# A change to a kernel

A Trainium2 kernel in raw Bass. Each change is traced through the code before it is run; then its result is given, and at the end why.

## The inputs

The reference program's inputs, by name, type and shape:

~~~text
x: float32 [1354, 256]
adj: float32 [1354, 1354]
L0_gnn_W: float32 [256, 256]
L0_gnn_a: float32 [512, 1]
L0_gnn_wtrans: float32 [512, 256]
L0_ffn_ln_scale: float32 [256]
L0_ffn_ln_bias: float32 [256]
L0_ffn_shared_in_w: float32 [1024, 256]
L0_ffn_shared_out_w: float32 [256, 512]
L0_ffn_shared_out_b: float32 [256]
L0_ffn_expert_in_w: float32 [1024, 256]
L0_ffn_expert_out_weight: float32 [8, 256, 512]
L0_ffn_expert_out_bias: float32 [8, 256]
L0_ffn_group_gate_w: float32 [2, 256]
L0_ffn_expert_gate_w: float32 [8, 256]
L0_ffn_group_bias: float32 [2]
L0_ffn_expert_bias: float32 [8]
~~~

## The kernel

This version passes the check below. Parts that the changes do not touch are left out, as marked.

~~~python
from contextlib import ExitStack
import concourse.bass as bass
from concourse import mybir
P = 128
F32 = mybir.dt.float32
F16 = mybir.dt.float16
BF16 = mybir.dt.bfloat16
ALU = mybir.AluOpType
# ... lines 9 to 15 stand in the diff
X_SCALE = 2.0 ** 5
W_SCALE = 2.0 ** 8
V_SCALE = 2.0 ** 6
P_LOG_SCALE = 9.010913347279288
H_SCALE = 2.0 ** 4
CNT_SCALE = 2.0 ** 6
PREP_STEPS = 9
TAIL_STEPS = 7
GATE_STEPS = 10
def gnn_moe_kernel(nc, x, adj, gat_w, gat_a, wtrans, ln_pair, sh_in, sh_out, sh_out_b,
                   ex_in, ex_out, ex_out_b, group_gate, expert_gate, group_bias, expert_bias, out):
    N, C = x.shape
    T = -(-N // P)
    NP = T * P
    LAST = N - (T - 1) * P
    KC = C // P
    H = sh_out.shape[0]
    KH = H // P
    E = ex_out.shape[1]
# ... lines 35 to 46 stand in the diff
    NORM_PARTS = [(0, 2), (2, 6), (6, 8), (8, T)]
    assert C == 256 and KH == 4 and E == 8 and T == 11 and LAST > 64
    with ExitStack() as ctx:
        def sb(name, shape, dt=F32):
            return ctx.enter_context(nc.sbuf_tensor(name, shape, dt))
        def sem(name):
            return ctx.enter_context(nc.semaphore(name))
        xall = sb("xall", [P, T, C])
        ramp = sb("ramp", [P, T, P])
        s_row = sb("s_row", [P, NP])
        v_hi = sb("v_hi", [P, T, 2, VW + 1], F16)
        v_lo = sb("v_lo", [P, T, 2, C], F16)
        t_row = sb("t_row", [P, NP])
        st_col = sb("st_col", [P, T, 2])
# ... lines 61 to 63 left out
        so_lo = sb("so_lo", [P, KH, C], F16)
        ew = sb("ew", [P, 2, KH, E * C], F16)
        gates = sb("gates", [P, KC, G + E])
# ... lines 67 to 84 stand in the diff
        earlier = sb("earlier", [P, E, E])
        adj_sb = sb("adj_sb", [P, N])
        madj = sb("madj", [P, NP], BF16)
        ttr_out = sb("ttr_out", [P, N], BF16)
        stat = sb("stat", [P, 16])
        mcol = sb("mcol", [P, 2, P], BF16)
        mrow = sb("mrow", [P, 2, P], BF16)
# ... lines 92 to 95 left out
        p_hi, p_lo = (p_parts[:, h * part_size:(h + 1) * part_size].rearrange("p (u s n) -> p u s n", u=NU, s=2)
                      for h in range(2))
        tail_sb = sb("tail_sb", [P, 4, C])
        new, elu, x1, y = (tail_sb[:, n, :] for n in range(4))
# ... lines 100 to 112 left out
        picked = sb("picked", [P, E])
        comb = sb("comb", [P, E])
        cnt = sb("cnt", [P, P], F16)
        cnt_t = sb("cnt_t", [P, P], F16)
# ... lines 117 to 120 left out
        acc_o = sb("acc_o", [P, C])
# ... lines 122 to 127 left out
        inp_hi = sb("inp_hi", [P, KC, NP], F16)
        inp_lo = sb("inp_lo", [P, KC, NP], F16)
        wt_hi = sb("wt_hi", [P, 2 * KC, C], F16)
        wt_lo = sb("wt_lo", [P, 2 * KC, C], F16)
        gw_sb = early(KC * C).rearrange("p (k c) -> p k c", c=C)
        ga_sb = early(2 * C).rearrange("p (k c) -> p k c", c=C)
        wa_out = early(C)
# ... lines 135 to 141 stand in the diff
        bn0 = sb("bn0", [P, T, 6])
        mv0 = sb("mv0", [P, T, 2])
# ... lines 144 to 150 stand in the diff
        f_ps = [psum[:, 4 + i, :] for i in range(4)]
        s_ps = psum[:, 2, :]
        s_rest_ps = psum[:, 6:8, :].rearrange("p b n -> p (b n)")
# ... lines 154 to 161 stand in the diff
        last_logit_ps = acc_ps[0][:, 0:G + E]
        cnt_ps = f_ps[2].bitcast(F16)
        x_in = [sem(f"x_in{i}") for i in range(len(X_PARTS) + 1)]
        gat_in = sem("gat_in")
        small_in = sem("small_in")
# ... lines 167 to 169 left out
        consts = sem("consts")
# ... lines 171 to 179 left out
        rows_done = sem("rows_done")
# ... lines 181 to 184 left out
        row_mean_done = sem("row_mean_done")
        st_cols_ready = sem("st_cols_ready")
        tcols = sem("tcols")
        ramp_ready = sem("ramp_ready")
        v_mm = sem("v_mm")
        vh_done = sem("vh_done")
# ... lines 191 to 198 stand in the diff
        w_pool_chain = sem("w_pool_chain")
        bias_done = sem("bias_done")
# ... lines 201 to 223 left out
        flat_l = sem("flat_l")
# ... lines 225 to 230 left out
        cnt_ready = sem("cnt_ready")
# ... lines 232 to 235 left out
        hid_done = [sem("hid_shared"), sem("hid_expert")]
        hhi_done = [sem("hhi_shared"), sem("hhi_expert")]
        hlo_done = [sem("hlo_shared"), sem("hlo_expert")]
        so_mm = sem("so_mm")
        so_used = sem("so_used")
        comb_ready = sem("comb_ready")
        half_added = sem("half_added")
        pair_mm = sem("pair_mm")
        pair_used = sem("pair_used")
        out_stored = sem("out_stored")
# ... lines 246 to 250 left out
        class Chain:
# ... lines 252 to 255 left out
            def link(self, ins):
                self.k += 1
                ins.then_inc(self.s, 1)
                self.eng.wait_ge(self.s, self.t * self.per_tile + self.k)
            def done(self):
# ... lines 261 to 266 stand in the diff
            lst = [(wtrans.rearrange("(b p) c -> p b c", p=P), wt_hi, wt_lo)]
            for w, src in ((0, sh_in), (1, ex_in)):
# ... lines 269 to 278 left out
        BY_POOL = [2, 3, 4, 5, 8, 10, 12]
# ... lines 280 to 294 left out
        def _(sp):
# ... lines 296 to 305 left out
            sp.dma_start(gw_sb[:, :, :], gat_w.rearrange("(k p) c -> p k c", p=P)).then_inc(gat_in, 16)
            sp.dma_start(ga_sb[:, :, :], gat_a.partition_broadcast(P)).then_inc(gat_in, 16)
            load_weight(0)
            sp.dma_start(adj_sb[:, :], adj[0:P, :]).then_inc(adj_in, 16)
            for n in range(1, STAGES):
                load_weight(n)
            sp.dma_start(gates[:, :, 0:G], group_gate.rearrange("(k p) g -> p k g", p=P)).then_inc(small_in, 16)
            sp.dma_start(gates[:, :, G:G + E], expert_gate.rearrange("(k p) g -> p k g", p=P)).then_inc(small_in, 16)
            sp.dma_start(gate_bias[:, 0:G], group_bias.partition_broadcast(P)).then_inc(small_in, 16)
# ... lines 315 to 329 stand in the diff
            sp.dma_start(adj_sb[:, :], adj[2 * P:3 * P, :]).then_inc(adj_in, 16)
            with sp.Fori(2, T - 2) as t:
                sp.wait_ge(madj_ready, t + 1)
                sp.dma_start(adj_sb[:, :], adj[bass.ds((t + 1) * P, P), :]).then_inc(adj_in, 16)
                store(t - 2, (t - 2) * P, 0, P)
            sp.wait_ge(madj_ready, T - 1)
            for row, part, n in TAIL:
                sp.dma_start(adj_sb[part:part + n, :], adj[row:row + n, :]).then_inc(adj_in, 16)
# ... lines 338 to 343 left out
        def _(pool):
            nc.gpsimd.memset(xall[:, T - 1, :], 0.0).then_inc(x_pad, 1)
            steps = [0]
            def link(ins):
                steps[0] += 1
                ins.then_inc(pool_chain, 1)
                pool.wait_ge(pool_chain, steps[0])
# ... lines 351 to 354 left out
            for m in (ident_f, ident_b, ident_h):
                nc.gpsimd.affine_select(out=m[:, :], in_=m[:, :], compare_op=ALU.not_equal, fill=1.0, base=0,
# ... lines 357 to 378 stand in the diff
                nc.gpsimd.tensor_tensor(rs0[:, a:b], rs0[:, a:b], neg_half[:, a:b], ALU.pow).then_inc(rstd0, 1)
            def rstd(t):
                pool.wait_ge(stats1, t + 1)
                nc.gpsimd.tensor_tensor(mv[:, 3:4], mv[:, 2:3], neg_half[:, 0:1], ALU.pow).then_inc(rstd1, 1)
            def weight_split(n):
                _, hi, lo = weights[n]
                k = 2 * BY_POOL.index(n)
                pool.wait_ge(staged[n % STAGES], 16 * (n // STAGES + 1))
                st = stage[:, n % STAGES, :]
                nc.gpsimd.tensor_scalar(flat_free(hi), st, W_SCALE, 1.0, ALU.mult, ALU.mult).then_inc(w_pool_chain, 1)
                pool.wait_ge(w_pool_chain, k + 1)
                nc.gpsimd.tensor_scalar(st, st, W_SCALE, 1.0, ALU.mult, ALU.mult).then_inc(w_pool_chain, 1)
                pool.wait_ge(w_pool_chain, k + 2)
                nc.gpsimd.tensor_tensor(flat_free(lo), st, flat_free(hi), ALU.subtract).then_inc(w_lo_pool, 1)
            def lows(t, u):
                w = UNITS[u][1] * P
                pool.wait_ge(phi_done, NU * t + u + 1)
                nc.gpsimd.tensor_tensor(p_lo[:, u, :, 0:w], prob[:, u % 2, :, 0:w], p_hi[:, u, :, 0:w], ALU.subtract).then_inc(plo_done, 1)
            def flat_low(t):
                pool.wait_ge(flat_h, t + 1)
                nc.gpsimd.tensor_tensor(flat_lo[:, :, :], flat[:, :, :], flat_hi[:, :, :], ALU.subtract).then_inc(flat_l, 1)
            def hid_low(t, w):
                pool.wait_ge(hhi_done[w], t + 1)
                r = rows(t)
                nc.gpsimd.tensor_tensor(h_lo[:, w, :, 0:r], by_chunk(hid, r), h_hi[:, w, :, 0:r], ALU.subtract).then_inc(hlo_done[w], 1)
            def tile(t):
                f = t - 1
# ... lines 406 to 421 stand in the diff
                tile(t)
            flat_low(T - 1)
# ... lines 424 to 426 left out
        def _(act):
            def weight_hi(n):
                src, hi, _ = weights[n]
                act.wait_ge(staged[n % STAGES], 16 * (n // STAGES + 1))
                nc.scalar.activation(flat_free(hi), stage[:, n % STAGES, :], ACT.Copy, scale=W_SCALE).then_inc(w_hi, 1)
            def normalise(t):
                act.wait_ge(normed0, t + 1)
                nc.scalar.activation(inp[:, t, :], xall[:, t, :], ACT.Identity, bias=norm0[:, 1, t:t + 1],
                                     scale=norm0[:, 0, t:t + 1]).then_inc(inp_ready, 1)
# ... lines 436 to 446 left out
            def row_sums(h, k):
                n = KC * h + k
                after(act, sums_ready, n)
                nc.scalar.activation(summed[:, :], (inp_hi, inp_lo)[h][:, k, :], ACT.Copy, accum_out=row_sum[:, h, k:k + 1]).then_inc(sums_ready, 1)
# ... lines 451 to 453 left out
            row_sums(0, 1)
            act.wait_ge(t_mm, 1)
# ... lines 456 to 462 stand in the diff
                for j in range(j0, j1):
                    nc.scalar.activation(ramp[:, j, :], s_row[:, i], ACT.Relu, bias=t_ramp[:, j:j + 1], scale=1.0 - SLOPE).then_inc(ramp_ready, 1)
            def exps(t, u):
                w = UNITS[u][1] * P
                for s in range(2):
                    act.wait_ge(z_done[s], NU * t + u + 1)
                pr = prob[:, u % 2, :, 0:w]
                nc.scalar.activation(pr, pr, ACT.Exp).then_inc(exp_done, 1)
            def highs(t, u):
                w = UNITS[u][1] * P
                act.wait_ge(exp_done, NU * t + u + 1)
                after(act, att_done, NU * (t - 1) + u + 1)
                nc.scalar.activation(p_hi[:, u, :, 0:w], prob[:, u % 2, :, 0:w], ACT.Copy).then_inc(phi_done, 1)
            def mrow_copy(t):
                act.wait_ge(mrow_tr, t + 1)
                nc.scalar.activation(mrow[:, :, :], mrow_ps[:, 0:2 * P].rearrange("p (s n) -> p s n", s=2), ACT.Copy).then_inc(mrow_ready, 1)
# ... lines 479 to 490 left out
            def tanhs(t, w):
                act.wait_ge(in_mm[w], t + 1)
                nc.scalar.activation(by_chunk(gact, rows(t)), by_chunk(f_ps[2 - 2 * w], rows(t)), ACT.Tanh, scale=0.5 / (X_SCALE * W_SCALE)).then_inc(tanh_done[w], 1)
            def hid_high(t, w):
                act.wait_ge(hid_done[w], t + 1)
                after(act, *((so_mm, t) if w == 0 else (pair_mm, NPAIR * t)))
                nc.scalar.activation(h_hi[:, w, :, 0:rows(t)], by_chunk(hid, rows(t)), ACT.Copy).then_inc(hhi_done[w], 1)
            def route_exp(t):
                act.wait_ge(negmax, t + 1)
                nc.scalar.activation(e8[:, :], z8[:, :], ACT.Exp, bias=route[:, 0:1], accum_out=route[:, 1:2]).then_inc(e8_done, 1)
            def cnt_copy(t):
# ... lines 502 to 525 stand in the diff
                first = isinstance(t, int) and t == 1
                exps(t, 0)
                highs(t, 0)
                if first:
# ... lines 530 to 537 stand in the diff
                exps(t, 2)
                highs(t, 2)
                tanhs(f, 1)
# ... lines 541 to 546 stand in the diff
                    mrow_copy(t + 1)
                elu_part(t)
            def last_tile():
                f = T - 1
                flat_part(f)
# ... lines 552 to 559 stand in the diff
            row_sums(1, 0)
            v_high(1)
            act.wait_ge(s_mm, 1)
            nc.scalar.activation(s_row[:, 0:512], s_ps, ACT.Copy, scale=1.0 / (X_SCALE * W_SCALE)).then_inc(rows_done, 1)
            row_sums(1, 1)
            v_high(2)
            v_high(3)
            act.wait_ge(tcols, 2)
# ... lines 568 to 583 stand in the diff
            tile(1, True)
            with act.Fori(2, T - 1) as t:
# ... lines 586 to 589 left out
        def _(dve):
            steps = [0]
            def link(ins):
                steps[0] += 1
                ins.then_inc(start_chain, 1)
                dve.wait_ge(start_chain, steps[0])
            def weight_lo(n):
                _, hi, lo = weights[n]
# ... lines 598 to 604 stand in the diff
                for t in range(a, b):
                    link(nc.vector.bn_stats(bn0[:, t, :], xall[:, t, :]))
                    nc.vector.bn_aggr(mv0[:, t, :], bn0[:, t, :]).then_inc(stats0, 1)
            def norms(part):
# ... lines 609 to 611 left out
                nc.vector.scalar_tensor_tensor(out=norm0[:, 1, a:b], in0=mv0[:, a:b, 0], scalar=-1.0, in1=norm0[:, 0, a:b],
                                               op0=ALU.mult, op1=ALU.mult).then_inc(normed0, b - a)
# ... lines 614 to 649 left out
            weight_lo(0)
            def columns():
                dve.wait_ge(st_cols_ready, 1)
# ... lines 653 to 659 stand in the diff
                link(nc.vector.tensor_copy(t_parts[:, :, 3], r))
                link(nc.vector.tensor_tensor(q, r, t_parts[:, :, 3], ALU.subtract))
                link(nc.vector.tensor_copy(t_parts[:, :, 4], q))
                nc.vector.tensor_tensor(t_parts[:, :, 5], q, t_parts[:, :, 4], ALU.subtract).then_inc(tcols, 1)
            prep = Chain(dve, prep_chain, PREP_STEPS)
            def column(cols, t):
                return cols[:, t:t + 1] if isinstance(t, int) else cols[:, bass.ds(t, 1)]
            def prepare_mask(t, last=False):
                prep.tile(t)
# ... lines 669 to 672 left out
            top, neg_bottom = stat[:, 8:9], stat[:, 9:10]
            def prepare_max(s):
                hold()
                prep.link(nc.vector.tensor_tensor_reduce(out=ttr_out[:, :], in0=madj[:, 0:N], in1=t_row[:, 0:N], scale=1.0,
                                                         scalar=-2 * BIG, op0=(ALU.add, ALU.subtract)[s], op1=ALU.max,
                                                         accum_out=(top, neg_bottom)[s]))
            def prepare_shift(t):
# ... lines 680 to 691 stand in the diff
                nc.vector.tensor_tensor(mcol[:, :, 2], q, mcol[:, :, 1], ALU.subtract).then_inc(mcol_ready, 1)
                prep.done()
            def prepare(t, last=False):
# ... lines 695 to 698 left out
            def scores(t, u):
                j0, n = UNITS[u]
                w = n * P
                after(dve, plo_done, (NU * t, NU * (t - 1) + 2, NU * t + 1)[u])
                dve.wait_ge(ramp_ready, T * t + j0 + n)
                for s in range(2):
                    dve.wait_ge(q_ready[s], NU * t + u + 1)
                    q3 = q_ps[s][:, 0:w].rearrange("p (j i) -> p j i", i=P)
                    o3 = prob[:, u % 2, s, 0:w].rearrange("p (j i) -> p j i", i=P)
                    nc.vector.tensor_tensor(o3, q3, ramp[:, j0:j0 + n, :], ALU.subtract if s else ALU.add).then_inc(z_done[s], 1)
# ... lines 709 to 740 left out
            def gate(t):
# ... lines 742 to 744 left out
                for g in range(G):
                    e = slice(g * EG, (g + 1) * EG)
                    ins = nc.vector.tensor_scalar(z8[:, e], gl[:, G + g * EG:G + (g + 1) * EG], pen[:, g:g + 1], None, ALU.add)
# ... lines 748 to 753 left out
                gates_c.link(nc.vector.tensor_tensor(cmp_eq[:, :, :], cmp_eq[:, :, :], earlier[:, :, :], ALU.mult))
                gates_c.link(nc.vector.tensor_tensor(cmp_gt[:, :, :], cmp_gt[:, :, :], cmp_eq[:, :, :], ALU.add))
# ... lines 756 to 762 stand in the diff
                gates_c.link(nc.vector.scalar_tensor_tensor(out=route[:, 3:4], in0=route[:, 1:2], scalar=TOP_EPS, in1=route[:, 2:3],
                                                            op0=ALU.mult, op1=ALU.add))
                gates_c.link(nc.vector.reciprocal(route[:, 4:5], route[:, 3:4]))
                nc.vector.tensor_scalar(comb[:, :], comb[:, :], route[:, 4:5], 1.0 / (H_SCALE * W_SCALE), ALU.mult, ALU.mult).then_inc(comb_ready, 1)
                gates_c.done()
            def swiglu(t, w, first=None):
                first = w == 0 if first is None else first
                r = rows(t)
                a, b, g = by_chunk(f_ps[2 - 2 * w], r), by_chunk(f_ps[3 - 2 * w], r), by_chunk(gact, r)
                dve.wait_ge(tanh_done[w], t + 1)
                nc.vector.scalar_tensor_tensor(out=g, in0=g, scalar=1.0, in1=a, op0=ALU.add, op1=ALU.mult).then_inc(gact_done, 1)
                dve.wait_ge(gact_done, 2 * t + (1 if first else 2))
                after(dve, *((hlo_done[1], t) if first else (hlo_done[1 - w], t + 1)))
                nc.vector.scalar_tensor_tensor(out=by_chunk(hid, r), in0=b, scalar=0.5 * H_SCALE / (X_SCALE * W_SCALE) ** 2, in1=g,
                                               op0=ALU.mult, op1=ALU.mult).then_inc(hid_done[w], 1)
            def add_shared(t):
                dve.wait_ge(so_mm, t + 1)
                after(dve, out_stored, 16 * t)
                nc.vector.scalar_tensor_tensor(out=acc_o[:, :], in0=f_ps[3][:, 0:C], scalar=1.0 / (H_SCALE * W_SCALE), in1=x1[:, :],
                                               op0=ALU.mult, op1=ALU.add).then_inc(so_used, 1)
# ... lines 783 to 796 stand in the diff
            def tile(t, more, last_next=False):
                f = t - 1
# ... lines 799 to 841 stand in the diff
            weight_lo(1)
            dve.wait_ge(rows_done, 1)
# ... lines 844 to 846 left out
            v_low(1)
# ... lines 848 to 882 stand in the diff
                tile(t, True)
# ... lines 884 to 887 left out
        def _(pe):
            mm = nc.tensor.matmul
            pe.wait_ge(consts, 1)
# ... lines 891 to 929 left out
            for t in range(6, T):
                ins = st_cols(t)
            ins.then_inc(st_cols_ready, 1)
# ... lines 933 to 950 stand in the diff
                    ins = nc.tensor.transpose(mrow_ps[:, s * P:(s + 1) * P], mcol[:, s, :], ident_b[:, :])
                ins.then_inc(mrow_tr, 1)
            def shifts(t, u):
                j0, n = UNITS[u]
                pe.wait_ge(mrow_ready, t + 1)
                for s in range(2):
                    after(pe, z_done[s], NU * t + u)
                    for j in range(n):
                        o = q_ps[s][:, j * P:(j + 1) * P]
                        mm(o, lhsT=t_rows[:, j0 + j, :], rhs=mrow[:, s, :], start=True, stop=False)
                        ins = mm(o, lhsT=madj[:, (j0 + j) * P:(j0 + j + 1) * P], rhs=ident_b[:, :], start=False, stop=True)
                    ins.then_inc(q_ready[s], 1)
            def attend(t, u):
                j0, n = UNITS[u]
                pe.wait_ge(plo_done, NU * t + u + 1)
                if u == 0:
                    after(pe, acc_used, t)
                for s in range(2):
                    for j in range(n):
# ... lines 970 to 979 stand in the diff
                after(pe, pair_used, NPAIR * (t - 1) + 1)
                for k in range(KC):
                    ins = nc.tensor.transpose(f_ps[0][:, k * P:(k + 1) * P], y[:, k * P:(k + 1) * P], ident_f[:, :])
                ins.then_inc(flat_tr, 1)
            def gate_logits(t, logit_ps):
                pe.wait_ge(flat_f, KC * (t + 1))
                for k in range(KC):
                    ins = mm(logit_ps, lhsT=flat[:, k, :], rhs=gates[:, k, :], start=(k == 0), stop=(k == KC - 1))
                ins.then_inc(logits, 1)
# ... lines 989 to 998 stand in the diff
                        after(pe, pair_used, NPAIR * t)
                    bank = f_ps[2 - 2 * w + half]
                    for c in range(KH):
                        cols = slice(half * H + c * P, half * H + (c + 1) * P)
                        terms = [(a, b, k) for k in range(KC) for a, b in ((in_hi, flat_hi), (in_hi, flat_lo), (in_lo, flat_hi))]
                        for n, (a, b, k) in enumerate(terms):
                            ins = mm(bank[:, c * P:c * P + rows(t)], lhsT=a[:, w, k, cols], rhs=b[:, k, 0:rows(t)], start=(n == 0), stop=(n == len(terms) - 1))
                ins.then_inc(in_mm[w], 1)
            def counts(t):
                pe.wait_ge(cnt_ready, t + 1)
                pe.wait_ge(hid_done[0], t + 1)
                nc.tensor.transpose(cnt_ps[:, 0:P], cnt[:, :], ident_h[:, :]).then_inc(cnt_tr, 1)
# ... lines 1011 to 1028 stand in the diff
                for k in range(KH):
                    mm(bank, lhsT=h_hi[:, 1, k, :], rhs=ew[:, 0, k, cols], start=(k == 0), stop=False)
                    mm(bank, lhsT=h_hi[:, 1, k, :], rhs=ew[:, 1, k, cols], start=False, stop=False)
                    ins = mm(bank, lhsT=h_lo[:, 1, k, :], rhs=ew[:, 0, k, cols], start=False, stop=(k == KH - 1))
                ins.then_inc(pair_mm, 1)
            def tile(t, more):
                f = t - 1
                first = isinstance(t, int) and t == 1
# ... lines 1037 to 1066 left out
                    mrow_part(t + 1)
                expert_pair(f, 1)
# ... lines 1069 to 1089 stand in the diff
            pe.wait_ge(rows_done, 1)
            st_row(s_ps, 0, 0, 4).then_inc(s_mm, 1)
# ... lines 1092 to 1094 left out
            pe.wait_ge(tcols, 3)
            pe.wait_ge(rows_done, 2)
# ... lines 1097 to 1117 stand in the diff
            with pe.Fori(2, T - 1) as t:
                tile(t, True)
# ... lines 1120 to 1154 left out
~~~

## The check

Each version is built for the chip and then run in the instruction-level simulator with its race detector on. The run must end, and the outputs must be finite and agree with the reference within bounds. A version can fail by a data race, a semaphore race, a deadlock, NaN or inf, wrong values, a read of memory that it has not written, or a refusal by the build. The simulator fills memory that was never written with NaN and refuses most reads of bytes that still belong to an earlier tile. The race detector takes semaphore waits and drains, with what follows from them, as order. Queue order serves between TensorE's matmuls and transposes, except in the row-tile case below; on another engine it does not order a compute instruction's write after an earlier compute instruction's read, whatever the distance. It also counts as data races, when nothing orders them, two engines on one PSUM bank and 32-partition quadrant, reads included; two matmuls from different row tiles of one tiling mode into one bank and quadrant; and two Pool instructions in which different Q7 cores both read or both write the same 16 partitions, the cores being counted from each operand's start partition. A wait on an engine's compute instruction covers its earlier compute instructions. Most reads of SBUF or PSUM bytes last written under another tensor's name are refused, padding included.

## Change 1, to the kernel above

~~~diff
--- before.py
+++ after.py
@@ -9,7 +9,7 @@
 ACT = mybir.ActivationFunctionType
 AX_X = mybir.AxisListType.X
 BIG = 1e30
-NO_NEIGHBOUR = -1e29
+FAR = 2.0 ** 96
 SLOPE = 0.2
 EPS = 1e-5
 TOP_EPS = 1e-8
@@ -35,12 +35,12 @@
     G = group_gate.shape[1]
     EG = E // G
     VW = C + 1
-    NN = 6
     UNITS = [(0, 4), (4, 4), (8, T - 8)]
     NU = len(UNITS)
+    LOW = 32
     STAGES = 6
     PAIR_BANK = [0, 2, 3, 1]
-    LAST_ORDER = [0, 3, 1, 2]
+    END_ORDER = [0, 1, 3, 2], [0, 3, 1, 2]
     NPAIR = E // 2
     TAIL = [((T - 1) * P, 0, 64), ((T - 1) * P + 64, 64, LAST - 64)]
     X_PARTS = [(0, 2), (2, 6), (6, T - 1)]
@@ -67,18 +67,15 @@
         gate_bias = sb("gate_bias", [P, G + E])
         lnsb = sb("lnsb", [P, 2, KC])
         bias_rows = sb("bias_rows", [P, C])
-        bias_hi = sb("bias_hi", [P, C], F16)
-        bias_lo = sb("bias_lo", [P, C], F16)
-        mean_hi = sb("mean_hi", [P, 2, VW + 1], F16)
-        mean_lo = sb("mean_lo", [P, 2, C], F16)
+        bias_parts = sb("bias_parts", [P, C], F16)
         ident_b = sb("ident_b", [P, P], BF16)
         ident_h = sb("ident_h", [P, P], F16)
         ident_f = sb("ident_f", [P, P])
         t_parts = sb("t_parts", [P, T, 6], BF16)
         t_rows = sb("t_rows", [P, T, P], BF16)
         t_ramp = sb("t_ramp", [P, T])
+        t_pad = sb("t_pad", [P, T])
         slope_s = sb("slope_s", [P, T])
-        one_col = sb("one_col", [P, 1])
         neg_half = sb("neg_half", [P, T])
         signs = sb("signs", [P, 2])
         unscale = sb("unscale", [P, 2])
@@ -135,7 +132,6 @@
         row_sum = sb("row_sum", [P, 2, KC])
         row_mean = sb("row_mean", [P, KC])
         summed = early(NP // 2).bitcast(F16)
-        mean_x = sb("mean_x", [P, 2, KC, P], F16)
         wa = sb("wa", [P, KC, 2])
         wa_parts = sb("wa_parts", [P, 2, KC, 2], F16)
         wa_rep = sb("wa_rep", [P, 2, KC, 2, P], F16)
@@ -144,7 +140,6 @@
         rs0 = sb("rs0", [P, T])
         norm0 = sb("norm0", [P, 2, T])
         t_rest = sb("t_rest", [P, 2, T])
-        mean_f = sb("mean_f", [P, 2, C])
         psum = ctx.enter_context(nc.psum_tensor("psum", [P, 8, 512], F32))
         q_ps = [psum[:, 0, :], psum[:, 1, :]]
         acc_ps = [psum[:, 2, :], psum[:, 3, :]]
@@ -154,8 +149,8 @@
         t_ps = psum[:, 5:8, :].rearrange("p b n -> p (b n)")
         tr_ps = [psum[:, n, 0:KC * P] for n in (0, 3, 4, 7)]
         st_cols_ps = psum[:, 1, 0:2 * T]
-        v_ps = [psum[:, n, :] for n in (0, 4, 6, 7)]
-        mean_ps = v_ps[T % 4]
+        V_BANK = [0, 4, 6, 7, 0, 4, 6, 7, 3, 4, 6]
+        v_ps = [psum[:, n, :] for n in V_BANK]
         mrow_ps = f_ps[1].bitcast(BF16)
         t_rows_ps = psum[:, 2:4, :].rearrange("p b n -> p (b n)").bitcast(BF16)
         logit_ps = f_ps[0][:, C:C + G + E]
@@ -191,8 +186,6 @@
         vl_done = sem("vl_done")
         t_rows_tr = sem("t_rows_tr")
         t_rows_done = sem("t_rows_done")
-        mean_mm = sem("mean_mm")
-        mean_done = sem("mean_done")
         w_hi = sem("w_hi")
         w_lo = sem("w_lo")
         w_lo_pool = sem("w_lo_pool")
@@ -261,6 +254,8 @@
                 assert self.k == self.per_tile, (self.s, self.k)
         def rows(t):
             return LAST if isinstance(t, int) and t == T - 1 else P
+        def t_is_end(t):
+            return isinstance(t, int) and t == T - 1
         def by_chunk(ap, r):
             return ap[:, :].rearrange("p (k n) -> p k n", n=P)[:, :, 0:r]
         def weight_list():
@@ -315,15 +310,19 @@
             sp.dma_start(gate_bias[:, G:G + E], expert_bias.partition_broadcast(P)).then_inc(small_in, 16)
             sp.dma_start(lnsb[:, :, :], ln_pair).then_inc(small_in, 16)
             sp.wait_ge(zeros, 1)
-            sp.dma_start(bias_rows[0:E, :], ex_out_b).then_inc(small_in, 16)
-            sp.dma_start(bias_rows[E:E + 1, :], sh_out_b.rearrange("(o c) -> o c", o=1)).then_inc(small_in, 16)
+            for r in (0, LOW):
+                sp.dma_start(bias_rows[r:r + E, :], ex_out_b).then_inc(small_in, 16)
+                sp.dma_start(bias_rows[r + E:r + E + 1, :], sh_out_b.rearrange("(o c) -> o c", o=1)).then_inc(small_in, 16)
             for n in range(STAGES, len(weights)):
                 load_weight(n)
                 if n == STAGES + 1:
                     sp.wait_ge(madj_ready, 1)
                     sp.dma_start(adj_sb[:, :], adj[P:2 * P, :]).then_inc(adj_in, 16)
             def store(t, row, part, n):
-                sp.wait_ge(pair_used, NPAIR * (t + 1))
+                if isinstance(t, int) and t == T - 1:
+                    sp.wait_ge(so_used, T)
+                else:
+                    sp.wait_ge(pair_used, NPAIR * (t + 1))
                 sp.dma_start(out[row:row + n, :] if isinstance(row, int) else out[bass.ds(row, n), :],
                              acc_o[part:part + n, :]).then_inc(out_stored, 16)
             sp.wait_ge(madj_ready, 2)
@@ -357,22 +356,24 @@
                                         pattern=[[-1, P]], channel_multiplier=1)
             nc.gpsimd.memset(t_parts[:, :, 0:3], 1.0)
             pool.wait_ge(zeros, 1)
-            nc.gpsimd.memset(mcol[:, 0, 3:NN], 1.0)
-            nc.gpsimd.memset(mcol[:, 1, 3:NN], -1.0)
-            nc.gpsimd.memset(one_col[:, :], 1.0)
+            nc.gpsimd.memset(mcol[:, 0, 3:6], 1.0)
+            nc.gpsimd.memset(mcol[:, 1, 3:6], -1.0)
             nc.gpsimd.memset(signs[:, 0:1], -1.0)
             nc.gpsimd.memset(signs[:, 1:2], 1.0)
             nc.gpsimd.memset(unscale[:, 0:1], 1.0 / V_SCALE)
             nc.gpsimd.memset(unscale[:, 1:2], -1.0 / V_SCALE)
-            nc.gpsimd.memset(cnt[:, E:E + 1], CNT_SCALE)
-            nc.gpsimd.affine_select(out=mean_hi[:, :, C:VW + 1], in_=mean_hi[:, :, C:VW + 1], compare_op=ALU.not_equal, fill=1.0,
-                                    base=-NN, pattern=[[0, 2], [0, VW + 1 - C]], channel_multiplier=1)
+            nc.gpsimd.memset(cnt[:, E:E + LOW + 1:LOW], CNT_SCALE)
             nc.gpsimd.memset(v_hi[:, :, :, C:VW + 1], 1.0)
-            nc.gpsimd.memset(madj[:, N:NP], -BIG)
+            nc.gpsimd.memset(madj[:, N:N + 1], -FAR)
+            nc.gpsimd.memset(madj[:, N + 1:NP], -BIG)
+            nc.gpsimd.memset(s_row[:, N:NP], 0.0)
+            nc.gpsimd.memset(t_pad[:, :], 0.0)
             nc.gpsimd.memset(t_row[:, N:NP], 0.0)
             link(nc.gpsimd.memset(earlier[:, :, :], 1.0))
             nc.gpsimd.affine_select(out=earlier[:, :, :], in_=earlier[:, :, :], compare_op=ALU.is_gt, fill=0.0,
-                                    base=0, pattern=[[1, E], [-1, E]], channel_multiplier=0).then_inc(consts, 1)
+                                    base=0, pattern=[[1, E], [-1, E]], channel_multiplier=0)
+            nc.gpsimd.affine_select(out=t_pad[:, :], in_=t_pad[:, :], compare_op=ALU.is_gt, fill=-BIG,
+                                    base=N, pattern=[[-P, T]], channel_multiplier=-1).then_inc(consts, 1)
             for a, b in NORM_PARTS:
                 pool.wait_ge(stats0, b)
                 link(nc.gpsimd.tensor_scalar(rs0[:, a:b], mv0[:, a:b, 1], EPS, None, ALU.add))
@@ -406,16 +407,18 @@
                 flat_low(f)
                 lows(t, 0)
                 lows(t, 1)
-                if isinstance(t, int):
-                    weight_split(BY_POOL[-1])
                 hid_low(f, 0)
                 lows(t, 2)
                 hid_low(f, 1)
+                if isinstance(t, int):
+                    weight_split(BY_POOL[-1])
                 rstd(t)
-            for n in BY_POOL[:-1]:
+            for n in BY_POOL[:-2]:
                 weight_split(n)
-            for u in range(NU):
-                lows(0, u)
+            lows(0, 0)
+            lows(0, 1)
+            lows(0, 2)
+            weight_split(BY_POOL[-2])
             rstd(0)
             tile(1)
             with pool.Fori(2, T) as t:
@@ -456,7 +459,7 @@
             nc.scalar.activation(t_row[:, 0:N], t_ps[:, 0:N], ACT.Copy, scale=1.0 / (X_SCALE * W_SCALE)).then_inc(rows_done, 1)
             def v_high(j):
                 act.wait_ge(v_mm, j + 1)
-                nc.scalar.activation(v_hi[:, j, :, 0:C], v_ps[j % 4].rearrange("p (s c) -> p s c", s=2), ACT.Copy,
+                nc.scalar.activation(v_hi[:, j, :, 0:C], v_ps[j].rearrange("p (s c) -> p s c", s=2), ACT.Copy,
                                      scale=V_SCALE / (X_SCALE * W_SCALE)).then_inc(vh_done, 1)
             def ramps(t, j0=0, j1=T):
                 i = slice(t * P, (t + 1) * P) if isinstance(t, int) else bass.ds(t * P, P)
@@ -502,24 +505,18 @@
                 act.wait_ge(cnt_tr, t + 1)
                 nc.scalar.activation(cnt_t[:, :], cnt_ps[:, 0:P], ACT.Copy).then_inc(cnt_copied, 1)
             def first_tile():
-                exps(0, 0)
-                highs(0, 0)
-                exps(0, 1)
-                highs(0, 1)
                 exps(0, 2)
                 highs(0, 2)
-                act.wait_ge(mean_done, 1)
-                nc.scalar.activation(mean_hi[:, :, 0:C], mean_f[:, :, :], ACT.Copy).then_inc(mean_done, 1)
                 weight_hi(6)
                 ramps(1)
                 mrow_copy(1)
                 weight_hi(7)
                 elu_part(0)
-                act.wait_ge(small_in, 7 * 16)
-                nc.scalar.activation(bias_hi[:, :], bias_rows[:, :], ACT.Copy, scale=H_SCALE * W_SCALE / CNT_SCALE).then_inc(bias_done, 1)
+                act.wait_ge(small_in, 9 * 16)
+                nc.scalar.activation(bias_parts[:, :], bias_rows[:, :], ACT.Copy, scale=H_SCALE * W_SCALE / CNT_SCALE).then_inc(bias_done, 1)
                 weight_hi(9)
                 act.wait_ge(s_mm, 2)
-                nc.scalar.activation(s_row[:, 512:NP], s_rest_ps[:, 0:NP - 512], ACT.Copy, scale=1.0 / (X_SCALE * W_SCALE)).then_inc(rows_done, 1)
+                nc.scalar.activation(s_row[:, 512:N], s_rest_ps[:, 0:N - 512], ACT.Copy, scale=1.0 / (X_SCALE * W_SCALE)).then_inc(rows_done, 1)
             def tile(t, more):
                 f = t - 1
                 flat_part(f)
@@ -530,8 +527,6 @@
                     weight_hi(11)
                 exps(t, 1)
                 highs(t, 1)
-                if first:
-                    weight_hi(13)
                 route_exp(f)
                 tanhs(f, 0)
                 hid_high(f, 0)
@@ -541,6 +536,7 @@
                 cnt_copy(f)
                 hid_high(f, 1)
                 if first:
+                    weight_hi(13)
                     act.wait_ge(rows_done, 3)
                 if more:
                     ramps(t + 1)
@@ -552,8 +548,8 @@
                 tanhs(f, 1)
                 hid_high(f, 1)
                 tanhs(f, 0)
+                hid_high(f, 0)
                 route_exp(f)
-                hid_high(f, 0)
                 cnt_copy(f)
             v_high(0)
             act.wait_ge(inp_l, T)
@@ -568,16 +564,20 @@
             act.wait_ge(rows_done, 2)
             ramps(0, 0, 4)
             v_high(4)
-            ramps(0, 4, 8)
-            v_high(5)
-            ramps(0, 8, T)
-            v_high(6)
             act.wait_ge(t_rows_tr, 1)
             nc.scalar.activation(t_rows[0:6, :, :], t_rows_ps[0:6, 0:NP].rearrange("p (t n) -> p t n", n=P), ACT.Copy).then_inc(t_rows_done, 1)
+            v_high(5)
+            ramps(0, 4, 8)
+            mrow_copy(0)
+            v_high(6)
+            ramps(0, 8, T)
             v_high(7)
+            exps(0, 0)
             v_high(8)
-            mrow_copy(0)
+            highs(0, 0)
             v_high(9)
+            exps(0, 1)
+            highs(0, 1)
             v_high(10)
             first_tile()
             act.wait_ge(ln_scaled, 1)
@@ -598,7 +598,7 @@
                 dve.wait_ge(w_hi, BY_ACT_DVE.index(n) + 1)
                 nc.vector.scalar_tensor_tensor(out=flat_free(lo), in0=stage[:, n % STAGES, :], scalar=W_SCALE, in1=flat_free(hi),
                                                op0=ALU.mult, op1=ALU.subtract).then_inc(w_lo, 1)
-            for buf in (bias_rows[:, :], mcol[:, :, :], cnt[:, :], mean_hi[:, :, :], mean_x[:, :, :, :]):
+            for buf in (bias_rows[:, :], mcol[:, :, :], cnt[:, :]):
                 nc.vector.memset(buf, 0.0)
             nc.vector.memset(t_rows[:, :, :], 0.0).then_inc(zeros, 1)
             def statistics(a, b):
@@ -653,7 +653,8 @@
                 nc.vector.tensor_scalar(st_col[:, :, :], st_cols_ps.rearrange("p (t s) -> p t s", s=2), 1.0 / (X_SCALE * W_SCALE),
                                         None, ALU.mult).then_inc(tcols, 1)
                 dve.wait_ge(tcols, 1)
-                nc.vector.tensor_scalar(t_ramp[:, :], st_col[:, :, 1], 1.0 - SLOPE, None, ALU.mult).then_inc(tcols, 1)
+                nc.vector.scalar_tensor_tensor(out=t_ramp[:, :], in0=st_col[:, :, 1], scalar=1.0 - SLOPE, in1=t_pad[:, :],
+                                               op0=ALU.mult, op1=ALU.add).then_inc(tcols, 1)
                 nc.vector.tensor_scalar(slope_s[:, :], st_col[:, :, 0], -SLOPE, None, ALU.mult)
                 r, q = t_rest[:, 0, :], t_rest[:, 1, :]
                 link(nc.vector.tensor_scalar(r, st_col[:, :, 1], SLOPE, None, ALU.mult))
@@ -680,12 +681,10 @@
                 a, lr, q, r = stat[:, 0:2], stat[:, 2:4], stat[:, 4:6], stat[:, 6:8]
                 s = column(st_col[:, :, 0], t)
                 nc.vector.tensor_tensor(stat[:, 0:1], top, s, ALU.add)
-                nc.vector.tensor_scalar(mcol[:, 0, NN:NN + 1], top, NO_NEIGHBOUR, None, ALU.is_lt)
-                nc.vector.tensor_scalar(mcol[:, 1, NN:NN + 1], top, NO_NEIGHBOUR, None, ALU.is_lt)
                 prep.link(nc.vector.tensor_tensor(stat[:, 1:2], s, neg_bottom, ALU.subtract))
                 prep.link(nc.vector.scalar_tensor_tensor(out=lr, in0=a, scalar=SLOPE, in1=a, op0=ALU.mult, op1=ALU.max))
                 prep.link(nc.vector.scalar_tensor_tensor(out=r, in0=lr, scalar=column(slope_s, t), in1=signs[:, :], op0=ALU.add, op1=ALU.mult))
-                prep.link(nc.vector.tensor_scalar(r, r, P_LOG_SCALE, -NO_NEIGHBOUR, ALU.add, ALU.min))
+                prep.link(nc.vector.tensor_scalar(r, r, P_LOG_SCALE, FAR, ALU.add, ALU.min))
                 prep.link(nc.vector.tensor_copy(mcol[:, :, 0], r))
                 prep.link(nc.vector.tensor_tensor(q, r, mcol[:, :, 0], ALU.subtract))
                 prep.link(nc.vector.tensor_copy(mcol[:, :, 1], q))
@@ -756,7 +755,8 @@
                 gates_c.link(nc.vector.tensor_reduce(picked[:, :], cmp_gt[:, :, :], AX_X, ALU.add))
                 gates_c.link(nc.vector.tensor_scalar(picked[:, :], picked[:, :], 2.0, None, ALU.is_lt))
                 after(dve, cnt_tr, t)
-                nc.vector.tensor_scalar(cnt[:, 0:E], picked[:, :], CNT_SCALE, None, ALU.mult).then_inc(cnt_ready, 1)
+                nc.vector.tensor_scalar(cnt[:, 0:2 * LOW].rearrange("p (h n) -> p h n", h=2)[:, :, 0:E],
+                                        picked[:, :].unsqueeze(1).broadcast_to((P, 2, E)), CNT_SCALE, None, ALU.mult).then_inc(cnt_ready, 1)
                 dve.wait_ge(e8_done, t + 1)
                 gates_c.link(nc.vector.tensor_tensor_reduce(out=comb[:, :], in0=picked[:, :], in1=e8[:, :], scale=1.0, scalar=0.0,
                                                             op0=ALU.mult, op1=ALU.add, accum_out=route[:, 2:3]))
@@ -783,14 +783,19 @@
             def add_pair(t, p, n=None):
                 n = p if n is None else n
                 bank = f_ps[PAIR_BANK[p]]
+                last = isinstance(t, int) and t == T - 1
+                so_far = x1 if last and n == 0 else acc_o
                 if n == 0:
                     dve.wait_ge(comb_ready, t + 1)
+                if n == 0 and last:
+                    dve.wait_ge(out_stored, 16 * t)
+                elif n == 0:
                     dve.wait_ge(so_used, t + 1)
                 else:
                     dve.wait_ge(pair_used, NPAIR * t + n)
                 dve.wait_ge(pair_mm, NPAIR * t + n + 1)
                 nc.vector.scalar_tensor_tensor(out=acc_o[:, :], in0=bank[:, 0:C], scalar=comb[:, 2 * p:2 * p + 1],
-                                               in1=acc_o[:, :], op0=ALU.mult, op1=ALU.add).then_inc(half_added, 1)
+                                               in1=so_far[:, :], op0=ALU.mult, op1=ALU.add).then_inc(half_added, 1)
                 dve.wait_ge(half_added, NPAIR * t + n + 1)
                 nc.vector.scalar_tensor_tensor(out=acc_o[:, :], in0=bank[:, C:2 * C], scalar=comb[:, 2 * p + 1:2 * p + 2],
                                                in1=acc_o[:, :], op0=ALU.mult, op1=ALU.add).then_inc(pair_used, 1)
@@ -799,43 +804,47 @@
                 first = isinstance(t, int) and t == 1
                 scores(t, 0)
                 if first:
-                    weight_lo(7)
+                    weight_lo(6)
                 else:
                     add_pair(f - 1, 3)
                 scores(t, 1)
-                if first:
-                    weight_lo(9)
                 gate_start(f, logit_ps)
                 gate(f)
                 swiglu(f, 0)
                 if first:
-                    weight_lo(11)
+                    weight_lo(7)
+                    weight_lo(9)
                 scores(t, 2)
                 if first:
-                    weight_lo(13)
+                    weight_lo(11)
                 swiglu(f, 1)
                 if more:
                     prepare(t + 1, last_next)
+                if first:
+                    weight_lo(13)
                 add_shared(f)
                 tail_start(t)
                 add_pair(f, 0)
                 tail_middle(t)
                 add_pair(f, 1)
                 tail_end(t)
-                add_pair(f, 2)
+                add_pair(f, *((END_ORDER[0][2], 2) if t_is_end(t) else (2,)))
             def last_tile():
                 f = T - 1
-                add_pair(f - 1, 3)
+                add_pair(f - 1, END_ORDER[0][3], 3)
                 swiglu(f, 1, first=True)
+                swiglu(f, 0, first=False)
                 gate_start(f, last_logit_ps)
                 gate(f)
-                swiglu(f, 0, first=False)
-                add_shared(f)
-                for n, p in enumerate(LAST_ORDER):
+                for n, p in enumerate(END_ORDER[1]):
                     add_pair(f, p, n)
+                dve.wait_ge(so_mm, f + 1)
+                dve.wait_ge(pair_used, NPAIR * T)
+                nc.vector.scalar_tensor_tensor(out=acc_o[:, :], in0=f_ps[0][:, 0:C], scalar=1.0 / (H_SCALE * W_SCALE), in1=acc_o[:, :],
+                                               op0=ALU.mult, op1=ALU.add).then_inc(so_used, 1)
             def v_low(j):
                 dve.wait_ge(vh_done, j + 1)
-                nc.vector.scalar_tensor_tensor(out=v_lo[:, j, :, :], in0=v_ps[j % 4].rearrange("p (s c) -> p s c", s=2),
+                nc.vector.scalar_tensor_tensor(out=v_lo[:, j, :, :], in0=v_ps[j].rearrange("p (s c) -> p s c", s=2),
                                                scalar=V_SCALE / (X_SCALE * W_SCALE), in1=v_hi[:, j, :, 0:C],
                                                op0=ALU.mult, op1=ALU.subtract).then_inc(vl_done, 1)
             prepare_mask(0)
@@ -848,35 +857,34 @@
             columns()
             v_low(2)
             prepare_shift(0)
-            for j in range(3, T - 1):
+            for j in range(3, 6):
                 v_low(j)
-            scores(0, 0)
-            v_low(T - 1)
-            scores(0, 1)
             dve.wait_ge(sums_ready, 2 * KC)
             link(nc.vector.tensor_tensor(row_mean[:, :], row_sum[:, 0, :], row_sum[:, 1, :], ALU.add))
             nc.vector.tensor_scalar(row_mean[:, :], row_mean[:, :], 1.0 / N, None, ALU.mult).then_inc(row_mean_done, 1)
             dve.wait_ge(row_mean_done, 1)
-            nc.vector.tensor_copy(mean_x[:, 0, :, NN], row_mean[:, :]).then_inc(row_mean_done, 1)
+            nc.vector.tensor_copy(inp_hi[:, :, N], row_mean[:, :]).then_inc(row_mean_done, 1)
             dve.wait_ge(row_mean_done, 2)
-            nc.vector.tensor_tensor(mean_x[:, 1, :, NN], row_mean[:, :], mean_x[:, 0, :, NN], ALU.subtract).then_inc(row_mean_done, 1)
+            nc.vector.tensor_tensor(inp_lo[:, :, N], row_mean[:, :], inp_hi[:, :, N], ALU.subtract).then_inc(row_mean_done, 1)
+            v_low(6)
+            scores(0, 0)
+            v_low(7)
+            v_low(8)
+            scores(0, 1)
+            v_low(9)
+            scores(0, 2)
+            v_low(T - 1)
             prepare_mask(1)
             prepare_max(0)
-            scores(0, 2)
-            dve.wait_ge(mean_mm, 1)
-            nc.vector.tensor_scalar(mean_f[:, :, :], mean_ps.rearrange("p (s c) -> p s c", s=2), V_SCALE / (X_SCALE * W_SCALE),
-                                    None, ALU.mult).then_inc(mean_done, 1)
             prepare_max(1)
-            dve.wait_ge(mean_done, 2)
-            nc.vector.tensor_tensor(mean_lo[:, :, :], mean_f[:, :, :], mean_hi[:, :, 0:C], ALU.subtract).then_inc(mean_done, 1)
             prepare_shift(1)
-            weight_lo(6)
             tail_start(0)
             tail_middle(0)
             tail_end(0)
             dve.wait_ge(bias_done, 1)
             nc.vector.tensor_scalar(lnsb[:, :, :], lnsb[:, :, :], X_SCALE, None, ALU.mult).then_inc(ln_scaled, 1)
-            nc.vector.scalar_tensor_tensor(out=bias_lo[:, :], in0=bias_rows[:, :], scalar=H_SCALE * W_SCALE / CNT_SCALE, in1=bias_hi[:, :],
+            low = slice(LOW, 2 * LOW)
+            nc.vector.scalar_tensor_tensor(out=bias_parts[low, :], in0=bias_rows[low, :], scalar=H_SCALE * W_SCALE / CNT_SCALE, in1=bias_parts[low, :],
                                            op0=ALU.mult, op1=ALU.subtract).then_inc(bias_done, 1)
             tile(1, True)
             with dve.Fori(2, T - 2) as t:
@@ -933,18 +941,15 @@
             def v_tile(j):
                 if j >= 4:
                     pe.wait_ge(vl_done, j - 3)
+                if j == T - 3:
+                    pe.wait_ge(t_rows_done, 1)
+                if j == T - 1:
+                    pe.wait_ge(row_mean_done, 3)
                 terms = [(a, b, k) for k in range(KC) for a, b in ((inp_hi, wt_hi), (inp_hi, wt_lo), (inp_lo, wt_hi))]
                 for n, (a, b, k) in enumerate(terms):
-                    ins = mm(v_ps[j % 4], lhsT=a[:, k, j * P:(j + 1) * P], rhs=b[:, k:k + KC + 1:KC, :],
+                    ins = mm(v_ps[j], lhsT=a[:, k, j * P:(j + 1) * P], rhs=b[:, k:k + KC + 1:KC, :],
                              start=(n == 0), stop=(n == len(terms) - 1))
                 ins.then_inc(v_mm, 1)
-            def mean_of_v():
-                pe.wait_ge(row_mean_done, 3)
-                pe.wait_ge(vl_done, T - 3)
-                terms = [(h, b, k) for k in range(KC) for h, b in ((0, wt_hi), (0, wt_lo), (1, wt_hi))]
-                for n, (h, b, k) in enumerate(terms):
-                    ins = mm(mean_ps, lhsT=mean_x[:, h, k, :], rhs=b[:, k:k + KC + 1:KC, :], start=(n == 0), stop=(n == len(terms) - 1))
-                ins.then_inc(mean_mm, 1)
             def mrow_part(t):
                 pe.wait_ge(mcol_ready, t + 1)
                 for s in range(2):
@@ -970,10 +975,7 @@
                         i = slice(j * P, (j + 1) * P)
                         mm(acc_ps[s][:, 0:VW], lhsT=p_hi[:, u, s, i], rhs=v_hi[:, j0 + j, s, 0:VW], start=(j0 + j == 0), stop=False)
                         mm(acc_ps[s][:, 0:C], lhsT=p_hi[:, u, s, i], rhs=v_lo[:, j0 + j, s, :], start=False, stop=False)
-                        ins = mm(acc_ps[s][:, 0:VW], lhsT=p_lo[:, u, s, i], rhs=v_hi[:, j0 + j, s, 0:VW], start=False, stop=False)
-                    if u == NU - 1:
-                        mm(acc_ps[s][:, 0:C], lhsT=mrow[:, s, :], rhs=mean_lo[:, s, :], start=False, stop=False)
-                        ins = mm(acc_ps[s][:, 0:VW], lhsT=mrow[:, s, :], rhs=mean_hi[:, s, 0:VW], start=False, stop=True)
+                        ins = mm(acc_ps[s][:, 0:VW], lhsT=p_lo[:, u, s, i], rhs=v_hi[:, j0 + j, s, 0:VW], start=False, stop=(j0 + j == T - 1))
                 ins.then_inc(att_done, 1)
             def flat_transposes(t):
                 pe.wait_ge(y_ready, t + 1)
@@ -989,10 +991,12 @@
             def hidden(t, w, first=False):
                 pe.wait_ge(flat_l, t + 1)
                 for half in range(2):
-                    if w == 0:
+                    if first:
+                        pe.wait_ge(pair_used, NPAIR * (t - 1) + 3)
+                    elif w == 0 and isinstance(t, int) and t == T - 1:
+                        pe.wait_ge(pair_used, NPAIR * t)
+                    elif w == 0:
                         after(pe, pair_used, NPAIR * (t - 1) + 2 + half)
-                    elif half == 0 and first:
-                        pe.wait_ge(flat_l, t + 1)
                     elif half == 0:
                         pe.wait_ge(gl_done, t + 1)
                     else:
@@ -1011,18 +1015,23 @@
             def shared_out(t):
                 pe.wait_ge(hlo_done[0], t + 1)
                 pe.wait_ge(cnt_copied, t + 1)
-                o = f_ps[3][:, 0:C]
+                if isinstance(t, int) and t == T - 1:
+                    pe.wait_ge(pair_used, NPAIR * t + 1)
+                    o = f_ps[0][:, 0:C]
+                else:
+                    o = f_ps[3][:, 0:C]
                 for k in range(KH):
                     mm(o, lhsT=h_hi[:, 0, k, :], rhs=so_hi[:, k, :], start=(k == 0), stop=False)
                     mm(o, lhsT=h_hi[:, 0, k, :], rhs=so_lo[:, k, :], start=False, stop=False)
                     mm(o, lhsT=h_lo[:, 0, k, :], rhs=so_hi[:, k, :], start=False, stop=False)
-                mm(o, lhsT=cnt_t[:, :], rhs=bias_lo[:, :], start=False, stop=False)
-                mm(o, lhsT=cnt_t[:, :], rhs=bias_hi[:, :], start=False, stop=True).then_inc(so_mm, 1)
+                mm(o, lhsT=cnt_t[:, :], rhs=bias_parts[:, :], start=False, stop=True).then_inc(so_mm, 1)
             def expert_pair(t, p):
                 pe.wait_ge(hlo_done[1], t + 1)
                 if p == 1:
                     pe.wait_ge(cnt_copied, t + 1)
-                if p == 2:
+                if p == 2 and isinstance(t, int) and t == T - 1:
+                    pe.wait_ge(hid_done[0], t + 1)
+                elif p == 2:
                     pe.wait_ge(so_used, t + 1)
                 bank = f_ps[PAIR_BANK[p]]
                 cols = slice(2 * p * C, (2 * p + 2) * C)
@@ -1069,21 +1078,20 @@
                 if first:
                     low_done(pe, 13)
                     low_done(pe, 12)
-                expert_pair(f, 2)
+                expert_pair(f, END_ORDER[0][2] if t_is_end(t) else 2)
             def last_tile():
                 f = T - 1
                 flat_transposes(f)
-                expert_pair(f - 1, 3)
+                expert_pair(f - 1, END_ORDER[0][3])
                 hidden(f, 1, first=True)
                 hidden(f, 0)
                 pe.wait_ge(acc_used, T)
                 gate_logits(f, last_logit_ps)
-                expert_pair(f, LAST_ORDER[0])
-                expert_pair(f, LAST_ORDER[1])
+                expert_pair(f, END_ORDER[1][0])
                 counts(f)
+                for p in END_ORDER[1][1:]:
+                    expert_pair(f, p)
                 shared_out(f)
-                expert_pair(f, LAST_ORDER[2])
-                expert_pair(f, LAST_ORDER[3])
             low_done(pe, 0)
             v_tile(0)
             v_tile(1)
@@ -1097,21 +1105,22 @@
             for j in range(T):
                 ins = nc.tensor.transpose(t_rows_ps[0:6, j * P:(j + 1) * P], t_parts[:, j, :], ident_b[:, :])
             ins.then_inc(t_rows_tr, 1)
-            for j in range(5, 9):
-                v_tile(j)
+            v_tile(5)
             mrow_part(0)
+            v_tile(6)
+            v_tile(7)
+            pe.wait_ge(t_rows_done, 1)
+            pe.wait_ge(vl_done, 5)
+            shifts(0, 0)
+            v_tile(8)
             v_tile(9)
-            pe.wait_ge(t_rows_done, 1)
+            shifts(0, 1)
+            v_tile(T - 1)
+            shifts(0, 2)
             pe.wait_ge(vl_done, 9)
-            shifts(0, 0)
-            v_tile(T - 1)
-            shifts(0, 1)
-            shifts(0, 2)
-            pe.wait_ge(vl_done, T)
-            mean_of_v()
             attend(0, 0)
             attend(0, 1)
-            pe.wait_ge(mean_done, 3)
+            pe.wait_ge(vl_done, T)
             attend(0, 2)
             mrow_part(1)
             tile(1, True)
~~~

### Trace

1. The hunks, in order.
 - Constants: `FAR` replaces `NO_NEIGHBOUR`, `NN` goes, `LOW` and `END_ORDER` come in.
 - Buffers: `bias_parts` and `t_pad` added; `mean_*`, `bias_hi`, `bias_lo`, `one_col` removed.
 - PSUM: `V_BANK` names a bank per tile, with tile 8 in bank 3.
 - `mean_mm` and `mean_done` go.
 - SP: bias rows load twice; the last store waits `so_used`.
 - Pool: new memsets and a `t_pad` select; weight splits 10 and 12 move.
 - ACT: prologue reordered, `s_row` copied only to N, 9*16 on `small_in`.
 - DVE: `t_ramp` gets `t_pad`; `cnt` is written twice; the mean goes to `inp_hi/lo[:, :, N]`; pair order, weights and prologue move.
 - PE: `v_tile` waits, `attend` without mean matmuls, `hidden`, `shared_out`, `expert_pair`, order of prologue and last tile.

2. Pool setup. `t_pad` is zeroed, then `link(... memset(earlier ...))` waits on a later instruction of the queue, which covers the memset. The final select carries `consts`. Its value is N - 128t - p, so index N and beyond get -BIG. DVE reads `t_pad` in `columns` after `st_cols_ready`, which PE raises after `pe.wait_ge(consts, 1)`. ACT's ramps follow `tcols` 2, so the `s_row[:, N:NP]` memset is ordered too.

3. The mean as an extra neighbour: does anything still read column N of `inp_hi` when DVE writes it? ACT's `row_sums` read whole rows, and DVE waits `sums_ready` 2*KC = 4 first. `columns` has waited for `st_cols_ready`. `st_row(s_ps, 0, 0, 4)` reads tiles 0 to 3. `v_tile(10)` waits `row_mean_done` 3, which is raised after the low part. The second `st_row`, feeding `s_mm` 2, is not printed. It uses banks 6 and 7, which hold v tiles until `v_low(10)`, so it belongs after them. ACT copies only up to N, so a changed column N there does no harm.

4. Arithmetic of a row without neighbours. For s=0, `top` is near -1e30, `lr` is -2e29, and the sign gives 2e29; the minimum with 2^96 (7.9e28) gives FAR. For s=1, a is +1e30 and the result is again FAR. 2^96 is exact in BF16, so the residual parts are 0. At column N, `shifts` adds FAR (small t is absorbed) and then -FAR: 0. The ramp there is Relu of about -1e30, or 0, so the weight is exp(0) = 1. Other columns are near -9e29 and give 0. An ordinary row sees -FAR at N and gets 0. `v_hi` holds its ones column for partition N. The result is mean over 1, finite.

5. V banks. Tile 4 waits `vl_done` 1 (bank 0), 5 waits 2 (bank 4), 6 waits 3 (bank 6), 7 waits 4 (bank 7), 9 waits 6 (bank 4, tile 5), 10 waits 7 (bank 6, tile 6). Tile 8 goes to bank 3, last held by `t_rows_ps`; `if j == T - 3: pe.wait_ge(t_rows_done, 1)` closes ACT's read. `shifts(0, 0)` writes bank 0 after `vl_done` 5, which is tile 4 read. Bank 1 held `st_cols_ps`, read before `tcols` 3. `attend(0, 0)` writes bank 3 after `vl_done` 9, which is tile 8 read by ACT and DVE. The Trainium skill says any two engines on one bank and quadrant collide, so these waits are what matters, and each is present.

6. Does the prologue cycle? PE: v5, `mrow_part(0)`, v6, v7, shifts 0, v8, v9, shifts 1, v10, shifts 2. ACT: `t_rows`, high 5, `mrow_copy(0)`, high 6, high 7, `exps(0,0)`, high 8, `highs(0,0)`, high 9, `exps(0,1)`. DVE: shift 0, low 3 to 5, mean, low 6, scores 0, low 7, 8, scores 1, low 9, scores 2, low 10. `mrow_copy(0)` needs `mcol_ready` after only `v_low(2)`. `v_low(6)` needs high 6, which follows it. Scores 0 needs shifts 0 (`vl_done` 5). `v_low(8)` needs high 8 behind `exps(0,0)`, already fed. Scores 2 needs `plo_done` 1, from Pool's `lows(0, 0)` behind split 8, whose load depends on weights 0 to 2 and `madj_ready` 1. No cycle.

7. Weights in tile 1. Load 12 waits weight 6 and load 13 waits weight 7. DVE does `weight_lo(6)` after scores(1,0) and `weight_lo(7)` after `swiglu(0,0)`, whose tanh ACT issues before `weight_hi(13)`. `prepare(2)` needs the adj load behind load 13, and weight 7 precedes it on DVE. ACT's `weight_hi(13)` follows `hid_high(0,1)`, fed by `swiglu(0,1)` before `weight_lo(13)`. Some PE `low_done` lines are left out; the shown 13 and 12 come after `mrow_part(2)`, consistent with this.

8. Bias. `small_in`: 2 gates + 2 biases + `lnsb` + 4 rows = 9. `bias_rows` was zeroed, so ACT fills all of `bias_parts`. DVE rewrites partitions 32 to 63 in place, all operands starting in one quadrant, after `bias_done` 1. `cnt[:, 8:41:32]` sets columns 8 and 40, and the two-block write covers 0 to 7 and 32 to 39. High and low halves both add, with unwritten columns zero.

9. `attend` and mcol. The last term has `stop` at j0+j = 10, and one `start` opens each bank. With the mean matmuls gone, `mrow` is read only by shifts, before the next `mrow_part` on the same PE queue. The deleted mcol writes were unlinked, so the chain still counts 9. Columns 6 onward remain zero from the memset.

10. End of kernel. In tile T-1, PE issues pairs 0, 1, 3 of T-2 and DVE adds 0, 1, then (3, n=2); pair 2 follows as n=3 on both. Pair 3's bank `f_ps[1]` was read by `swiglu(T-2,1)`, covered by `hlo_done[1]`. `hidden(T-1,1)` writes `f_ps[0:2]` after three pairs used; `hidden(T-1,0)` writes `f_ps[2:4]` after `NPAIR * t`.
 For T-1: pair 0 in `f_ps[0]` follows `hlo_done[1]`; `counts` follows `hid_done[0]`; pair 3 in `f_ps[1]`; pair 1 follows `cnt_copied`; pair 2 follows `hid_done[0]`; `shared_out` in `f_ps[0]` follows `pair_used` NPAIR*t+1. Every bank is freed.

11. DVE at the end. Pair 0 waits `out_stored` 16*(T-1), so `acc_o` is free, and takes x1 as its base. The closing add waits `so_mm` T and `pair_used` NPAIR*T, raising `so_used` to T, on which the store waits. ACT's order `hid_high(f,0)`, `route_exp`, `cnt_copy` matches DVE's swiglu before gate, so no cycle forms.

12. Weighing. No fault came out. The riskiest new accesses are v tile 8 in bank 3, closed by `t_rows_done` and `vl_done` 9, and the mean written into `inp_hi`, closed by `sums_ready` and `row_mean_done` 3. The remainder of doubt lies in lines left out (PE's second `st_row`, tile 1's weight waits). A pass is forecast.

Verdict before the run: it passes the check (chance of passing: 82 in 100).

### Result

The version passed the check.

## Why change 1 passed

A near version deadlocked:

~~~text
DeadlockException: Deadlock detected!
simulate(): machine quiescent with 61 timeline(s) still parked — deadlock:
  core 0 I-2177: parked on SemWait { wait: SyncWait { sync_type: semaphore, id: 182, ant_name: Some("hid_shared"), wait_mode: sem_ge_imm, wait_value: Some(1), wait_reg: None }, receive_overhead_ns: 29 }
  core 0 I-2195: parked on Devic
~~~

From that version to this one:

~~~diff
--- before.py
+++ after.py
@@ -528,6 +528,4 @@
                 exps(t, 1)
                 highs(t, 1)
-                if first:
-                    weight_hi(13)
                 route_exp(f)
                 tanhs(f, 0)
@@ -539,4 +537,5 @@
                 hid_high(f, 1)
                 if first:
+                    weight_hi(13)
                     act.wait_ge(rows_done, 3)
                 if more:
~~~

The place that could most easily have broken is tile 1, where slot 1 of the staging buffer is reused. `weight_hi(13)` waits on `staged[n % STAGES]` for 16 * (13 // 6 + 1) = 48, the third load into slot 13 % 6 = 1. Weight 7 was the previous user of that slot. The body of `load_weight` is not printed, but reusing the slot must wait for weight 7 to be consumed.

This change moves DVE's `weight_lo(7)` behind `swiglu(f, 0)`, and that swiglu waits on `tanh_done[0]`, raised by ACT's `tanhs(f, 0)`. In the near version `weight_hi(13)` stood before `tanhs(f, 0)` on ACT. It stood before `route_exp(f)` too, and DVE's `gate(f)`, ahead of the swiglu, waits on `e8_done` from it. ACT then waits for load 13, load 13 for `weight_lo(7)`, and DVE, before it reaches `weight_lo(7)`, for `route_exp(f)` and then the tanh, both behind ACT's wait; DVE stops first in the gate.

The message shows a wait for `hid_shared` 1, which `swiglu(0, 0)` would have raised. The parked instruction is likely PE's `pe.wait_ge(hid_done[0], t + 1)` in `counts`.

The passing version puts `weight_hi(13)` after `hid_high(f, 1)`. In the kernel before the change, `weight_lo(7)` followed `scores(t, 0)`, ahead of the swiglu, so the early `weight_hi(13)` was harmless.

The rule comes from the code: a wait on an in-order queue must not depend on work that needs a later instruction of that queue. The Trainium skill states strict FIFO for ScalarE and VectorE.

The trace in hindsight. The forecast was right. Step 7 decided it: it set `weight_lo(7)` behind `swiglu(0,0)`, "whose tanh ACT issues before `weight_hi(13)`", which is exactly the order the near version lacked. 

Step 7's "load 13 waits weight 7" rests on the unprinted body of `load_weight`, and its PE waits on lines left out. The near version's deadlock fits the first. Step 3's placing of the second `st_row` also rests on lines left out. The last step named bank 3 and the mean column as riskiest, while the tightest place was step 7's. The pass settles the doubts left over those lines as far as the simulator goes; a chip is not run.

To carry over. When a change moves the consumer of a staging slot behind work that waits on another engine, check that this engine does not first wait, earlier in its own queue, for the next load into the same slot.
